# A change to a kernel

A Trainium2 kernel in raw Bass. Each change is traced through the code before it is run; then its result is given, and at the end why.

## The inputs

From the reference program:

~~~python
kernel_name = 'mk_conv_attn_hybrid_d2_conv_nchw256_r4_91917a'
~~~

The reference program's inputs, by name, type and shape:

~~~text
x: float32 [32, 64, 32, 32]
L0_conv_info_w: float32 [16, 64]
L0_conv_info_b: float32 [16]
L0_conv_mask_w: float32 [16, 64]
L0_conv_mask_b: float32 [16]
L0_conv_out_w: float32 [64, 256]
L0_conv_out_b: float32 [64]
L1_attn_Wq: float32 [64, 64]
L1_attn_Wk: float32 [64, 64]
L1_attn_Wv: float32 [64, 64]
L1_attn_Wm: float32 [64, 64]
L1_attn_W1: float32 [128, 128]
L1_attn_W2: float32 [128, 64]
L1_attn_g1: float32 [64]
L1_attn_b1: float32 [64]
L1_attn_g2: float32 [64]
L1_attn_b2: float32 [64]
L1_ffn_gate_w: float32 [64, 8]
L1_ffn_gate_b: float32 [8]
L1_ffn_W1: float32 [8, 64, 128]
L1_ffn_b1: float32 [8, 128]
L1_ffn_W2: float32 [8, 128, 64]
L1_ffn_b2: float32 [8, 64]
~~~

## The kernel

This version passes the check below. Parts that the changes do not touch are left out, as marked.

~~~python
from contextlib import ExitStack
import numpy as np
import concourse.bass as bass
from concourse import mybir
F32 = mybir.dt.float32
F32R = mybir.dt.float32r
I32 = mybir.dt.int32
ALU = mybir.AluOpType
ACT = mybir.ActivationFunctionType
AX_X = mybir.AxisListType.X
P = 128
C = 64
IMGS = 32
T = 1024
PAIRS = IMGS // 2
G = 2
GROUPS = PAIRS // G
CH = 512
NCH = T // CH
TB = T // P
IC = 16
E = 8
# ... lines 23 to 25 left out
CH_UNITS = 2 * EP * 2
US = G * CH_UNITS
VW = P + 2
LN_EPS = 1e-5
ATT_EPS = 1e-6
LNS = 4
# ... lines 32 to 41 left out
B_IM, B_OUT, G1, B1, G2, B2, B1E, B2E = 0, 1, 2, 3, 4, 5, 8, 16
NREP = 6
NSEL = 2 * EP
NORMS = 2 * TB
FAR = 1e30
# ... lines 47 to 62 stand in the diff
    with ExitStack() as ctx:
        def sb(name, shape, dt=F32):
            return ctx.enter_context(nc.sbuf_tensor(name, shape, dt))
        def sem(name):
            return ctx.enter_context(nc.semaphore(name))
        def sems(name):
            return [sem(f"{name}{g}") for g in range(G)]
        W = sb("W", [P, NW])
        X = sb("X", [P, G, T])
        XB = sb("XB", [P, 2, G, T])
        XN = sb("XN", [P, G, T])
# ... lines 74 to 81 stand in the diff
        RZ = sb("RZ", [P, G, TB, HEADS])
        SM = sb("SM", [P, 4, G, NORMS])
        H = sb("H", [P, 2, 2, CH])
        ACC = sb("ACC", [P, G, 2, T])
        TM = sb("TM", [P, 2, CH])
        CW = sb("CW", [P, 2, CH])
        WMC = sb("WMC", [P, P])
        W2C = sb("W2C", [P, C])
        W1G = sb("W1G", [P, HID])
# ... lines 91 to 94 left out
        REP = sb("REP", [P, NREP + NSEL, P], F32R)
        ST = sb("ST", [P, G, 32])
        def psum(name, columns):
            return ctx.enter_context(nc.psum_tensor(name, [P, columns], F32))
        R = [psum(f"R{s}", T) for s in range(G)]
        HP = [psum(f"HP{e}", CH) for e in range(2)]
        YC = [psum(f"YC{k}", CH) for k in range(2)]
        def w(name, rows=slice(0, P)):
            a, n = COLS[name]
            return W[rows, a:a + n]
        def col(k, rows=slice(0, P)):
# ... lines 106 to 108 left out
        def half(c):
            return slice(c * CH, (c + 1) * CH)
        def token_blocks(c):
            return slice(c * TB // NCH, (c + 1) * TB // NCH)
        def img(k):
            return slice(k * C, (k + 1) * C)
        Q = [BIG[:, s, 0, :] for s in range(G)]
        K = [BIG[:, s, 1, :] for s in range(G)]
        V = [BIG[:, s, 2:4, :].rearrange("p a t -> p (a t)")[:, 0:TB * VW].rearrange("p (j c) -> p j c", c=VW)
             for s in range(G)]
        U = [[BIG[:, s, k, :] for k in range(2)] for s in range(G)]
        HA = [[BIG[:, s, 2 + k, :] for k in range(2)] for s in range(G)]
# ... lines 121 to 133 left out
        im_act = sem("im_act")
        hl_high = sem("hl_high")
        hl_done = sem("hl_done")
        rep_ps = sem("rep_ps")
# ... lines 138 to 140 left out
        oc_act = sem("oc_act")
# ... lines 142 to 170 left out
        x2_done = sem("x2_done")
        xf_done = sem("xf_done")
        sp_high = sem("sp_high")
        sp_low = sem("sp_low")
        s_in = sems("s_in")
        gate_ps = sem("gate_ps")
        lg_done = sem("lg_done")
        lg_shifted = sem("lg_shifted")
        gate_exp = sem("gate_exp")
        cw_done = sem("cw_done")
        cwt_ps = sem("cwt_ps")
        cwt_done = sem("cwt_done")
# ... lines 183 to 186 left out
        cwb_done = sem("cwb_done")
        y_ps = sem("y_ps")
        comb_done = sem("comb_done")
        acc_done = sem("acc_done")
        fin_ps = sem("fin_ps")
        fin_done = sem("fin_done")
        out_done = sems("out_done")
# ... lines 194 to 199 stand in the diff
            if c is None:
                return (n - 1) * G + s + 1
            return ((n - 1) * G + s) * NCH + c + 1
        LAST = NCH - 1
        def unit(u):
            return u // CH_UNITS, u // (2 * EP) % 2, u // 2 % EP, u % 2
        ADDS = US // EP * (EP - 1)
# ... lines 207 to 232 stand in the diff
            sp.dma_start(W[:, :], wpack).then_inc(w_in, 16)
            sp.dma_start(BIG[:, 0, 0, :], w1e).then_inc(w_in, 16)
            sp.dma_start(BIG[:, 0, 1:3, :].rearrange("p a t -> p (a t)")[:, 0:(NREP + NSEL) * P],
# ... lines 236 to 242 stand in the diff
                        for k in range(2):
                            sp.dma_start(U[s][k][0:C, :], XN[img(k), s, :]).then_inc(u_in[s], 16)
                            sp.dma_start(U[s][k][C:P, :], T2[img(k), s, :]).then_inc(u_in[s], 16)
                def next_input():
                    if isinstance(a, int) and a == GROUPS - 1:
                        return
                    for s in range(G):
                        sp.wait_ge(xs_done, nth(a + 1, s))
                        sp.dma_start(X[:, s, :], xd[a * G + G + s]).then_inc(x_in[s], 16)
                def expert_input():
                    for s in range(G):
                        sp.wait_ge(sp_low, nth(a + 1, s, LAST))
                        for k in range(2):
                            sp.dma_start(S[0:C, par, s, k, :].bitcast(F32), XN[img(k), s, :])\
                                .then_inc(s_in[s], 16)
                            sp.dma_start(S[C:P, par, s, k, :].bitcast(F32), T2[img(k), s, :])\
                                .then_inc(s_in[s], 16)
                def gate_weights():
                    sp.wait_ge(cwt_done, a + 1)
                    for s in range(G):
                        for part in range(2):
                            sp.dma_start(CT[16 * part:16 * part + 16, par, s, :].bitcast(F32),
                                         CHL[:, s, part, :]).then_inc(ct_in[s], 16)
# ... lines 266 to 277 stand in the diff
        def _(pe):
            mm = nc.tensor.matmul
            pe.wait_ge(w_in, 48)
            mm(R[0][:, 0:P], w("wm_t"), w("center"), start=True, stop=True)
# ... lines 282 to 291 stand in the diff
                        pe.wait_ge(gn_done, nth(a + 1, s))
                        mm(R[s][0:C, half(c)], w("wim"), XN[:, s, half(c)], start=True, stop=True).then_inc(im_ps, 1)
                def replicate(n):
# ... lines 295 to 305 stand in the diff
                        for h in range(2):
                            for k in range(2):
                                last = mm(R[s][img(k), half(c)], w("ow")[:, C * h:C * h + C],
                                          BIG[:, s, 2 * k + h, half(c)], start=(h == 0), stop=(h == 1))
                        last.then_inc(oc_ps, 1)
                def blocks(c):
                    return range(c * TB // NCH, (c + 1) * TB // NCH)
                def tokens(s, c, src):
                    for j in blocks(c):
                        last = nc.tensor.transpose(R[s][:, P * j:P * j + P], src[:, s, P * j:P * j + P], w("ident"))
                    return last
# ... lines 317 to 322 stand in the diff
                        pe.wait_ge(ln_tok, nth(a * LNS + k, s, c))
                        tokens(s, c, T1).then_inc(ln_back, 1)
                def query():
                    for s, c in PIECES:
                        pe.wait_ge(xb_part, nth(a + 1, s, c))
                        mm(R[s][:, half(c)], w("wq"), XN[:, s, half(c)], start=True, stop=True).then_inc(qk_ps, 1)
                def by_token(s, c, src, weights):
                    for j in blocks(c):
                        last = mm(R[s][:, P * j:P * j + P], src[:, s, P * j:P * j + P], weights,
                                  start=True, stop=True)
                    return last
                def key():
# ... lines 335 to 337 left out
                def value():
# ... lines 339 to 341 left out
                def key_value():
                    for s in range(G):
                        pe.wait_ge(v_done, nth(a + 1, s, LAST))
                        pe.wait_ge(ones_set, nth(a + 1, s))
                        for j in range(TB):
                            last = mm(R[s][:, 0:VW], K[s][:, P * j:P * j + P], V[s][:, j, :],
                                      start=(j == 0), stop=(j == TB - 1))
                        last.then_inc(kv_ps, 1)
                def denominator():
                    for s in range(G):
                        pe.wait_ge(kv_done, nth(a + 1, s))
                        for j in range(TB):
                            last = mm(R[s][:, HEADS * j:HEADS * j + HEADS], Q[s][:, P * j:P * j + P], KS[:, s, :],
                                      start=True, stop=True)
                        last.then_inc(den_ps, 1)
                def numerator():
                    for s, c in PIECES:
                        if c == 0:
                            pe.wait_ge(den_eps, nth(a + 1, s))
                        for j in blocks(c):
                            last = mm(R[s][:, P * j:P * j + P], Q[s][:, P * j:P * j + P], KVM[:, s, :],
                                      start=True, stop=True)
                        last.then_inc(num_ps, 1)
                def attended():
# ... lines 366 to 368 left out
                def message():
                    for s, c in PIECES:
                        pe.wait_ge(att_done, nth(a + 1, s, c))
                        by_token(s, c, T1, WMC[:, :]).then_inc(ln_ps, 1)
# ... lines 373 to 380 left out
                def hidden_out():
                    for s, c in PIECES:
                        pe.wait_ge(h_done, nth(a * 2 + 2, s, c))
                        for k in range(2):
                            last = mm(R[s][img(k), half(c)], W2C[:, :], HA[s][k][:, half(c)],
                                      start=True, stop=True)
                        last.then_inc(y2_ps, 1)
                def tokens_3():
                    for s, c in PIECES:
                        pe.wait_ge(y2_done, nth(a + 1, s, c))
                        tokens(s, c, T1).then_inc(ln_ps, 1)
# ... lines 392 to 397 stand in the diff
                        pe.wait_ge(xf_done, nth(a + 1, s, c))
                        for j in blocks(c):
                            last = mm(R[s][:, 2 * E * j:2 * E * (j + 1)], T1[:, s, P * j:P * j + P], w("gw"),
                                      start=True, stop=True)
                        if c == LAST:
# ... lines 403 to 410 stand in the diff
                    if u % CH_UNITS == 0:
                        pe.wait_ge(s_in[s], g * 64 + 64)
                    for e in range(2):
                        ex = 2 * ep + e
                        mm(HP[e][:, :], WEH[:, ex, :], S[:, p, s, k, half(c)], start=True, stop=False)
                        mm(HP[e][:, :], WEL[:, ex, :], S[:, p, s, k, half(c)], start=False, stop=True)\
                            .then_inc(l1_ps, 1)
                def gate_weights(u):
                    s, k, ep, c = unit(u)
                    if u % CH_UNITS == 0:
                        pe.wait_ge(ct_in[s], b * 32 + 32)
                    if u >= 2 or not (isinstance(b, int) and b == 0):
                        pe.wait_ge(comb_done, b * US + u - 1)
                    mm(YC[u % 2][:, :], REP[:, NREP + k * EP + ep, :], CT[:, 1 - par, s, half(c)],
                       start=True, stop=True).then_inc(cwb_ps, 1)
                def expert(u):
                    s, k, ep, c = unit(u)
                    if u == 0:
                        gate_weights(0)
                    pe.wait_ge(gelu_done, (b * US + u + 1) * 2)
                    if u + 1 < US:
                        hidden_layers(b, 1 - par, u + 1)
                        gate_weights(u + 1)
                    pe.wait_ge(cwb_done, b * US + u + 1)
                    for e in range(2):
                        ex = 2 * ep + e
                        last = mm(YC[u % 2][img(e), :], w("w2e")[:, C * ex:C * ex + C], H[:, u % 2, e, :],
                                  start=True, stop=True)
                    last.then_inc(y_ps, 1)
# ... lines 440 to 454 stand in the diff
                    "low_1": lambda: replicate(4), "high_1": lambda: replicate(5),
                    "conv_out": conv_out, "centre_1": centre_1,
                    "features_1": lambda: features(1),
                    "query": query, "key": key, "value": value, "key_value": key_value,
                    "denominator": denominator, "numerator": numerator, "attended": attended,
                    "message": message, "features_2": lambda: features(2),
                    "hidden_0": lambda: hidden(0), "hidden_1": lambda: hidden(1),
                    "hidden_out": hidden_out, "tokens_3": tokens_3,
                    "features_3": lambda: features(3), "centre_4": centre_4,
# ... lines 464 to 471 stand in the diff
            act.wait_ge(w_in, 48)
# ... lines 473 to 480 stand in the diff
                        f(T1[0:32, s, half(c)], R[s][0:32, half(c)], ACT.Relu, bias=col(B_IM, slice(0, 32)))
                        f(T1[32:64, s, half(c)], R[s][32:64, half(c)], ACT.Tanh, bias=BT[32:64, :], scale=0.5)\
                            .then_inc(im_act, 1)
                def info(k):
                    for s, c in PIECES:
                        act.wait_ge(rep_ps, nth(a * NREP + 3 * k + 1, s, c))
                        f(T2[:, s, half(c)], R[s][:, half(c)], ACT.Copy).then_inc(ir_done, 1)
                def conv_out():
                    for s, c in PIECES:
                        act.wait_ge(oc_ps, nth(a + 1, s, c))
                        f(T1[:, s, half(c)], R[s][:, half(c)], ACT.Relu, bias=col(B_OUT), scale=0.5).then_inc(oc_act, 1)
                def square(k):
                    for s, c in PIECES:
                        act.wait_ge(ln_ps, nth(a * LNS + k, s, c))
                        f(T2[:, s, half(c)], R[s][:, half(c)], ACT.Square).then_inc(ln_sq, 1)
                def features_1():
# ... lines 497 to 504 stand in the diff
                    for s, c in PIECES:
                        act.wait_ge(xf_done, nth(a + 1, s, c))
                        f(XR[:, s, half(c)], T1[:, s, half(c)], ACT.Copy).then_inc(sp_high, 1)
                def copy_out(ready, n, dst, done):
# ... lines 509 to 511 left out
                def exponential(n):
                    for s, c in PIECES:
                        act.wait_ge(qk_ps, nth(a * 2 + n, s, c))
                        f(T1[:, s, half(c)], R[s][:, half(c)], ACT.Exp).then_inc(qk_exp, 1)
                def value():
# ... lines 517 to 524 left out
                def exponential_of_gates():
                    act.wait_ge(lg_shifted, a + 1)
                    f(gt(1), gt(0), ACT.Exp).then_inc(gate_exp, 1)
                def gelu(g, u):
                    ep = unit(u)[2]
                    for e in range(2):
                        act.wait_ge(l1_ps, (g * US + u) * 2 + e + 1)
                        f(H[:, u % 2, e, :], HP[e][:, :], ACT.Gelu, bias=col(B1E + 2 * ep + e))\
                            .then_inc(gelu_done, 1)
                def gate_weights(u):
                    if u >= 2 or not (isinstance(b, int) and b == 0):
                        act.wait_ge(comb_done, b * US + u - 1)
                    act.wait_ge(cwb_ps, b * US + u + 1)
                    f(CW[:, u % 2, :], YC[u % 2][:, :], ACT.Copy).then_inc(cwb_done, 1)
                def expert(u):
                    if u == 0:
                        gate_weights(0)
# ... lines 542 to 548 stand in the diff
                    "attended": lambda: copy_out(att_ps, a + 1, T1, att_done),
                    "message": lambda: square(2),
                    "features_2": lambda: copy_out(ln_back, a * LNS + 2, T2, msg_norm),
                    "hidden_0": lambda: hidden(0), "hidden_1": lambda: hidden(1),
                    "hidden_out": lambda: copy_out(y2_ps, a + 1, T1, y2_done),
# ... lines 554 to 565 stand in the diff
                        nc.gpsimd.tensor_tensor(XB[:, par, s, :], XB[:, par, s, :], X[:, s, :], ALU.add)\
                            .then_inc(xs_done, 1)
                def expert(u):
                    s, k, ep, c = unit(u)
                    if ep:
# ... lines 571 to 578 stand in the diff
            dve.wait_ge(w_in, 48)
            raw = BIG[:, 0, 0, :].rearrange("p (e h) -> p e h", h=HID)
            v.tensor_copy(WEH[:, :, :], raw).then_inc(dve_prep, 1)
            v.tensor_copy(REP[:, :, :], BIG[:, 0, 1:3, :].rearrange("p a t -> p (a t)")
# ... lines 583 to 585 left out
            v.tensor_scalar(W1G[:, :], w("w1"), col(G1), None, ALU.mult).then_inc(dve_prep, 1)
            dve.wait_ge(prep_pe, 1)
            v.tensor_copy(WMC[:, :], R[0][:, 0:P]).then_inc(dve_prep, 1)
            v.tensor_copy(W2C[:, :], R[0][:, CH:CH + C]).then_inc(dve_prep, 1)
            v.tensor_copy(BH[:, :], R[1][:, 0:1]).then_inc(dve_prep, 1)
# ... lines 591 to 603 stand in the diff
                    for _ in range(3):
                        link(v.tensor_tensor(t, y, y, ALU.mult))
                        link(v.tensor_tensor(t, t, hz, ALU.mult))
                        link(v.scalar_tensor_tensor(out=y, in0=t, scalar=-1.5, in1=y, op0=ALU.add, op1=ALU.mult))
                def channel_stats():
                    for s in range(G):
                        dve.wait_ge(x_in[s], a * 16 + 16)
                        for c in range(NCH):
                            ins = v.bn_stats(ST[:, s, 6 * c:6 * c + 6], X[:, s, half(c)])
                        ins.then_inc(gn_part, 1)
# ... lines 614 to 617 left out
                def group_stats():
# ... lines 619 to 623 left out
                    for s in range(G):
                        dve.wait_ge(gn_dev, nth(a + 1, s))
                        v.scalar_tensor_tensor(out=SM[:, 0, s, 0:1], in0=ST[:, s, 14:15], scalar=ST[:, s, 14:15],
                                               in1=R[s][:, 1:2], op0=ALU.mult, op1=ALU.add).then_inc(gn_var, 1)
                    dve.wait_ge(gn_var, nth(a + 1, G - 1))
                    link(v.tensor_scalar(SM[:, 1, :, 0:1], SM[:, 0, :, 0:1], LN_EPS, 0.5, ALU.add, ALU.mult))
# ... lines 630 to 644 stand in the diff
                        if h == 0:
                            dve.wait_ge(ir_done, nth(a * 2 + k + 1, s, c))
                        dve.wait_ge(rep_ps, nth(a * NREP + 3 * k + h + 2, s, c))
                        v.scalar_tensor_tensor(out=BIG[:, s, 2 * k + h, half(c)], in0=R[s][:, half(c)], scalar=1.0,
                                               in1=T2[:, s, half(c)], op0=ALU.add, op1=ALU.mult)\
                            .then_inc(prod_done, 1)
                def conv_out():
                    for s, c in PIECES:
                        dve.wait_ge(oc_act, nth(a + 1, s, c))
# ... lines 654 to 657 left out
                def norms(t):
                    return t.rearrange("p (n c) -> p n c", c=C)
                def some_norms(c):
                    return slice(c * NORMS // NCH, (c + 1) * NORMS // NCH)
                def squares(k):
                    for s, c in PIECES:
                        dve.wait_ge(ln_sq, nth(a * LNS + k, s, c))
                        v.reduce_sum(SM[:, 0, s, some_norms(c)], norms(T2[:, s, half(c)]), AX_X).then_inc(ln_stat, 1)
                def rstd(k):
                    dve.wait_ge(ln_stat, nth(a * LNS + k, G - 1, LAST))
# ... lines 668 to 674 stand in the diff
                                        SM[:, 3, s, some_norms(c)].unsqueeze(2)
                                        .broadcast_to([P, NORMS // NCH, C]), ALU.mult).then_inc(ln_tok, 1)
                def elu_plus_one(n, dst):
                    for s, c in PIECES:
                        dve.wait_ge(qk_exp, nth(a * 2 + n, s, c))
                        v.tensor_scalar(T1[:, s, half(c)], T1[:, s, half(c)], 1.0, None, ALU.min).then_inc(qk_min, 1)
                    for s, c in PIECES:
                        dve.wait_ge(qk_min, nth(a * 2 + n, s, c))
                        v.scalar_tensor_tensor(out=dst[s][:, half(c)], in0=R[s][:, half(c)], scalar=0.0, in1=T1[:, s, half(c)],
                                               op0=ALU.max, op1=ALU.add).then_inc(qk_done, 1)
                def key_value():
# ... lines 686 to 691 left out
                def denominator():
                    for s in range(G):
                        dve.wait_ge(den_ps, nth(a + 1, s))
                        v.tensor_scalar(RZ[:, s, :, :], R[s][:, 0:TB * HEADS].rearrange("p (j h) -> p j h", h=HEADS),
                                        ATT_EPS, None, ALU.add).then_inc(den_eps, 1)
                    for s in range(G):
                        dve.wait_ge(den_eps, nth(a + 1, s))
                        v.reciprocal(RZ[:, s, :, :], RZ[:, s, :, :]).then_inc(den_done, 1)
                def numerator():
                    for s, c in PIECES:
# ... lines 702 to 704 left out
                        v.tensor_tensor(T2[:, s, half(c)].rearrange("p (h d) -> p h d", d=HD),
                                        R[s][:, half(c)].rearrange("p (h d) -> p h d", d=HD),
                                        RZ[:, s, token_blocks(c), :].rearrange("p j h -> p (j h)").unsqueeze(2)
                                        .broadcast_to([P, TB * HEADS // NCH, HD]), ALU.mult).then_inc(msg_done, 1)
                def features_3():
                    for s, c in PIECES:
                        if c == 0:
                            dve.wait_ge(xs_done, nth(a + 1, s))
                        dve.wait_ge(ln_back, nth(a * LNS + 3, s, c))
                        v.scalar_tensor_tensor(out=XB[:, par, s, half(c)], in0=R[s][:, half(c)], scalar=col(G2),
                                               in1=XB[:, par, s, half(c)], op0=ALU.mult, op1=ALU.add)\
                            .then_inc(x2_done, 1)
                def features_4():
                    for s, c in PIECES:
# ... lines 719 to 765 stand in the diff
                    ins.then_inc(ct_high, 1)
                    dve.wait_ge(ct_high, a + 1)
                    for s in range(G):
                        ins = v.tensor_tensor(CHL[:, s, 1, :], R[s][:, 0:P], CHL[:, s, 0, :], ALU.subtract)
                    ins.then_inc(cwt_done, 1)
                def expert(u):
                    s, k, ep, c = unit(u)
                    if ep and adds(u - 1):
                        dve.wait_ge(acc_done, b * ADDS + adds(u - 1))
                    dve.wait_ge(y_ps, b * US + u + 1)
                    dve.wait_ge(cwb_done, b * US + u + 1)
                    dst = TM[:, u % 2, :] if ep else ACC[:, s, k, half(c)]
                    v.scalar_tensor_tensor(out=dst, in0=YC[u % 2][:, :], scalar=col(B2E + ep), in1=CW[:, u % 2, :],
# ... lines 779 to 805 stand in the diff
    f = lambda n: np.asarray(inputs[n])
    wp = np.zeros((P, NW), np.float32)
    def put(name, a, rows=0, at=0):
        a = np.atleast_2d(a)
        c = COLS[name][0] + at
        wp[rows:rows + a.shape[0], c:c + a.shape[1]] = a
    info, mask, ow = f("L0_conv_info_w"), f("L0_conv_mask_w"), f("L0_conv_out_w")
    wm, w1, w2 = f("L1_attn_Wm"), f("L1_attn_W1"), f("L1_attn_W2")
    centre = np.eye(C, dtype=np.float32) - np.float32(1 / C)
# ... lines 815 to 841 left out
    put("gb", np.broadcast_to(np.tile(f("L1_ffn_gate_b"), 2 * TB), (P, 2 * TB * E)))
# ... lines 843 to 867 left out
~~~

## The check

Each version is built for the chip and then run in the instruction-level simulator with its race detector on. The run must end, and the outputs must be finite and agree with the reference within bounds. A version can fail by a data race, a semaphore race, a deadlock, NaN or inf, wrong values, a read of memory that it has not written, or a refusal by the build. The simulator fills memory that was never written with NaN and refuses most reads of bytes that still belong to an earlier tile. The race detector takes semaphore waits and drains, with what follows from them, as order. Queue order serves between TensorE's matmuls and transposes, except in the row-tile case below; on another engine it does not order a compute instruction's write after an earlier compute instruction's read, whatever the distance. It also counts as data races, when nothing orders them, two engines on one PSUM bank and 32-partition quadrant, reads included; two matmuls from different row tiles of one tiling mode into one bank and quadrant; and two Pool instructions in which different Q7 cores both read or both write the same 16 partitions, the cores being counted from each operand's start partition. A wait on an engine's compute instruction covers its earlier compute instructions. Most reads of SBUF or PSUM bytes last written under another tensor's name are refused, padding included.

## Change 1, to the kernel above

~~~diff
--- before.py
+++ after.py
@@ -47,16 +47,22 @@
 HEADS = P // HD
 RSQRT_GUESS = float(0x5F3759DF - 0x400000 - 0x80000000)
 SCHEDULE = [
-    ("channel_stats", 1), ("group_stats", 1), ("group_norm", 0), ("info_mask", 1), ("info_0", 1),
-    ("low_0", 1), ("high_0", 1), ("info_1", 1), ("low_1", 1), ("high_1", 0), ("conv_out", 1),
-    ("centre_1", 1), ("rstd_1", 1), ("norm_1", 1), ("features_1", 1), ("query", 1), ("key", 1),
-    ("value", 0), ("key_value", 0), ("denominator", 1), ("numerator", 0), ("attended", 0),
-    ("message", 1), ("rstd_2", 1), ("norm_2", 0), ("features_2", 1), ("hidden_0", 0), ("hidden_1", 0),
-    ("hidden_out", 0), ("tokens_3", 1), ("rstd_3", 1), ("norm_3", 1), ("features_3", 1), ("centre_4", 1),
-    ("rstd_4", 1), ("norm_4", 1), ("features_4", 1), ("gates", 1), ("gate_exp", 1), ("finish_0", 0),
-    ("choose_1", 1), ("choose_2", 1), ("gate_rows", 1), ("first_unit", 0), ("finish_1", 0),
+    ("channel_stats", 1), ("gates", 1), ("group_stats", 0), ("gate_exp", 1), ("group_norm", 0),
+    ("choose_1", 1), ("info_mask", 1), ("choose_2", 1), ("gate_rows", 0),
+    ("info_0", 1), ("low_0", 1), ("first_unit", 0), ("high_0", 1), ("info_1", 1), ("low_1", 1), ("high_1", 0),
+    ("conv_out", 1), ("finish_1", 0),
+    ("centre_1", 1), ("rstd_1", 1), ("norm_1_0", 0), ("norm_1_1", 1), ("features_1", 1), ("query", 1),
+    ("key", 1), ("value", 0), ("key_value", 0), ("denominator", 1), ("numerator", 0), ("attended", 0),
+    ("message", 1), ("rstd_2", 1), ("norm_2_0", 0), ("norm_2_1", 1), ("features_2", 1), ("hidden_0", 0),
+    ("hidden_1", 0), ("hidden_out", 1), ("tokens_3", 1), ("rstd_3", 1), ("norm_3_0", 0), ("norm_3_1", 1),
+    ("features_3", 1), ("finish_0", 0), ("centre_4", 1), ("rstd_4", 1), ("norm_4_0", 0), ("norm_4_1", 1),
+    ("features_4", 1),
 ]
+CHAIN_STEPS = (1 + LNS) * 11
+ROUTER_STEPS = 14
+ROUTER = ("gates", "gate_exp", "choose_1", "choose_2", "gate_rows", "first_unit")
 assert sum(n for _, n in SCHEDULE) == US
+TAIL = sum(n for _, n in SCHEDULE[:[name for name, _ in SCHEDULE].index("first_unit")])
 def build(nc, x, wpack, w1e, reps, out):
     xd = x.rearrange("(n two) c t -> n (two c) t", two=2)
     od = out.rearrange("(n two) c t -> n (two c) t", two=2)
@@ -74,8 +80,10 @@
         T1 = sb("T1", [P, G, T])
         T2 = sb("T2", [P, G, T])
         BIG = sb("BIG", [P, G, 4, T])
+        IM = sb("IM", [P, G, T], F32R)
         S = sb("S", [P, 2, G, 2, T], F32R)
         CT = sb("CT", [P, 2, G, T], F32R)
+        RT = sb("RT", [P, G, 5 * P + NORMS])
         CHL = sb("CHL", [P, G, 2, P])
         KVM = sb("KVM", [P, G, P])
         KS = sb("KS", [P, G, HEADS])
@@ -194,6 +202,7 @@
         ones_set = sem("ones_set")
         dve_prep = sem("dve_prep")
         chain = sem("chain")
+        router = sem("router")
         ct_high = sem("ct_high")
         PIECES = [(s, c) for s in range(G) for c in range(NCH)]
         def nth(n, s, c=None):
@@ -207,26 +216,46 @@
         def adds(u):
             return u // (2 * EP) * 2 * (EP - 1) + max(u % (2 * EP) - 2, 0)
         def gt(k):
-            return T1[:, :, P * k:P * k + P]
+            return RT[:, :, P * k:P * k + P]
         def rows(t):
             return t.rearrange("p g (r e) -> p g r e", e=E)
-        def groups(eng, run, apart=0):
-            run(0, None, 0)
-            run(1, 0, 1)
+        def turn(a, b, c, par, parts):
+            stages, started, left = {}, None, None
+            if c is not None:
+                ends, left = parts(None, c, 1 - par)
+                stages["finish_1"] = ends.get("finish_1")
+            if b is not None:
+                ends, started = parts(None, b, par)
+                stages["finish_0"] = ends.get("finish_0")
+                router, _ = parts(b, None, 1 - par)
+                stages.update((name, router.get(name)) for name in ROUTER)
+            if a is not None:
+                dense, _ = parts(a, None, par)
+                stages.update((name, f) for name, f in dense.items()
+                              if name not in ROUTER and not name.startswith("finish"))
+            u = US - TAIL
+            for name, units in SCHEDULE:
+                if stages.get(name):
+                    stages[name]()
+                if name == "first_unit":
+                    u, left = 0, started
+                for _ in range(units if left else 0):
+                    left(u)
+                    u += 1
+                if not left:
+                    u += units
+        def turns(eng, parts, apart=0):
+            turn(0, None, None, 0, parts)
+            turn(1, 0, None, 1, parts)
             with eng.Fori(0, GROUPS // 2 - 1 - apart) as i:
-                run(i * 2 + 2, i * 2 + 1, 0)
-                run(i * 2 + 3, i * 2 + 2, 1)
+                turn(i * 2 + 2, i * 2 + 1, i * 2, 0, parts)
+                turn(i * 2 + 3, i * 2 + 2, i * 2 + 1, 1, parts)
             for a in range(GROUPS - 2 * apart, GROUPS):
-                run(a, a - 1, a % 2)
-            run(None, GROUPS - 1, 0)
-        def interleave(a, b, stages, expert):
-            u = 0
-            for name, units in SCHEDULE:
-                if name in stages and (b if name.startswith("finish") else a) is not None:
-                    stages[name]()
-                for _ in range(units if b is not None else 0):
-                    expert(u)
-                    u += 1
+                turn(a, a - 1, a - 2, a % 2, parts)
+            turn(None, GROUPS - 1, GROUPS - 2, 0, parts)
+            turn(None, None, GROUPS - 1, 1, parts)
+        def exists(g):
+            return not isinstance(g, int) or 0 <= g < GROUPS
         block = ctx.enter_context(nc.Block())
         @block.sync
         def _(sp):
@@ -236,7 +265,7 @@
                          reps).then_inc(w_in, 16)
             for s in range(G):
                 sp.dma_start(X[:, s, :], xd[s]).then_inc(x_in[s], 16)
-            def run(a, b, par):
+            def parts(a, b, par):
                 def message_norm():
                     for s in range(G):
                         sp.wait_ge(msg_norm, nth(a + 1, s, LAST))
@@ -266,12 +295,10 @@
                 def store(s):
                     sp.wait_ge(fin_done, (b * G + s + 1) * NCH)
                     sp.dma_start(od[b * G + s], XB[:, 1 - par, s, :]).then_inc(out_done[s], 16)
-                def expert(u):
-                    pass
-                interleave(a, b, {"features_1": next_input, "features_2": message_norm,
+                return {"features_1": next_input, "features_2": message_norm,
                                   "features_4": expert_input, "gate_rows": gate_weights, "finish_0": lambda: store(0),
-                                  "finish_1": lambda: store(1)}, expert)
-            groups(sp, run, apart=1)
+                                  "finish_1": lambda: store(1)}, lambda u: None
+            turns(sp, parts, apart=1)
             for s in range(G):
                 sp.wait_ge(out_done[s], GROUPS * 16)
         @block.tensor
@@ -282,10 +309,12 @@
             mm(R[0][:, CH:CH + C], w("w2_t"), w("center")[:, 0:C], start=True, stop=True)
             mm(R[1][:, 0:1], w("w1"), col(B1), start=True, stop=True).then_inc(prep_pe, 1)
             pe.wait_ge(prep_done, 1)
-            def run(a, b, par):
+            def parts(a, b, par):
                 def group_stats():
                     for s in range(G):
                         pe.wait_ge(gn_stat, nth(a + 1, s))
+                        if exists(a - 1):
+                            pe.wait_ge(lg_done, nth(a, s))
                         mm(R[s][:, 0:2], w("pairavg"), ST[:, s, 12:14], start=True, stop=True).then_inc(gn_avg, 1)
                 def info_mask():
                     for s, c in PIECES:
@@ -295,11 +324,13 @@
                     for s, c in PIECES:
                         if n == 0:
                             pe.wait_ge(hl_done, nth(a + 1, s, c))
+                            if exists(a - 1):
+                                pe.wait_ge(cwt_done, a)
                         elif n % 3 == 1:
                             pe.wait_ge(ir_done, nth(a * 2 + n // 3 + 1, s, c))
                         else:
                             pe.wait_ge(prod_done, nth(a * 4 + (n + 1) // 3 + n // 3, s, c))
-                        mm(R[s][:, half(c)], REP[:, n, :], S[:, par, s, 0, half(c)], start=True, stop=True).then_inc(rep_ps, 1)
+                        mm(R[s][:, half(c)], REP[:, n, :], IM[:, s, half(c)], start=True, stop=True).then_inc(rep_ps, 1)
                 def conv_out():
                     for s, c in PIECES:
                         pe.wait_ge(prod_done, nth(a * 4 + 4, s, c))
@@ -317,6 +348,8 @@
                 def centre_1():
                     for s, c in PIECES:
                         pe.wait_ge(x1_done, nth(a + 1, s, c))
+                        if exists(a - 2):
+                            pe.wait_ge(fin_done, nth(a - 1, 1, LAST))
                         by_token(s, c, X, w("center")).then_inc(ln_ps, 1)
                 def features(k):
                     for s, c in PIECES:
@@ -392,6 +425,8 @@
                 def centre_4():
                     for s, c in PIECES:
                         pe.wait_ge(x2_done, nth(a + 1, s, c))
+                        if exists(a - 1):
+                            pe.wait_ge(fin_done, nth(a, 0, LAST))
                         by_token(s, c, XB[:, par, :, :], w("center")).then_inc(ln_ps, 1)
                 def gates():
                     for s, c in PIECES:
@@ -403,8 +438,10 @@
                             last.then_inc(gate_ps, 1)
                 def gate_rows():
                     pe.wait_ge(cw_done, a + 1)
-                    for s in range(G):
-                        last = nc.tensor.transpose(R[s][:, 0:P], T1[:, s, 0:P], w("ident"))
+                    if exists(a + 1):
+                        pe.wait_ge(im_act, nth(a + 2, G - 1, LAST))
+                    for s in range(G):
+                        last = nc.tensor.transpose(R[s][:, 0:P], RT[:, s, 0:P], w("ident"))
                     last.then_inc(cwt_ps, 1)
                 def hidden_layers(g, p, u):
                     s, k, ep, c = unit(u)
@@ -440,15 +477,13 @@
                 def finish(s):
                     pe.wait_ge(comb_done, b * US + (s + 1) * CH_UNITS)
                     pe.wait_ge(acc_done, b * ADDS + adds((s + 1) * CH_UNITS))
-                    if a is not None and s == 0:
-                        pe.wait_ge(xf_done, nth(a + 1, G - 1, LAST))
+                    if exists(b + 1 + s):
+                        pe.wait_ge(oc_act if s else x2_done, nth(b + 2 + s, 0, LAST))
                     for c in range(NCH):
-                        if s:
-                            pe.wait_ge(fin_done, b * G * NCH + c + 1)
                         for k in range(2):
-                            last = mm(R[c][img(k), CH:T], w("fold"), ACC[:, s, k, half(c)], start=True, stop=True)
+                            last = mm(R[0][img(k), half(c)], w("fold"), ACC[:, s, k, half(c)], start=True, stop=True)
                         last.then_inc(fin_ps, 1)
-                interleave(a, b, {
+                return {
                     "group_stats": group_stats, "info_mask": info_mask,
                     "info_0": lambda: replicate(0), "low_0": lambda: replicate(1),
                     "high_0": lambda: replicate(2), "info_1": lambda: replicate(3),
@@ -464,8 +499,8 @@
                     "features_4": lambda: features(4), "gates": gates, "gate_rows": gate_rows,
                     "first_unit": lambda: hidden_layers(a, par, 0),
                     "finish_0": lambda: finish(0), "finish_1": lambda: finish(1),
-                }, expert)
-            groups(pe, run)
+                }, expert
+            turns(pe, parts)
         @block.scalar
         def _(act):
             f = nc.scalar.activation
@@ -473,8 +508,7 @@
             f(BT[:, :], col(B_IM), ACT.Copy, scale=0.5).then_inc(prep_split, 1)
             act.wait_ge(prep_done, 1)
             act.wait_ge(prep_split, 1)
-            def run(a, b, par):
-                first = b is None or (isinstance(b, int) and b == 0)
+            def parts(a, b, par):
                 def info_mask():
                     for s, c in PIECES:
                         act.wait_ge(im_ps, nth(a + 1, s, c))
@@ -497,8 +531,8 @@
                     for s, c in PIECES:
                         act.wait_ge(ln_back, nth(a * LNS + 1, s, c))
                         f(XN[:, s, half(c)], R[s][:, half(c)], ACT.Copy)
-                        if c == 0 and not first:
-                            act.wait_ge(out_done[s], b * 16)
+                        if c == 0 and exists(a - 2):
+                            act.wait_ge(out_done[s], a * 16 - 16)
                         f(XB[:, par, s, half(c)], R[s][:, half(c)], ACT.Identity, bias=col(B2)).then_inc(xb_part, 1)
                 def features_4():
                     copy_out(ln_back, a * LNS + 4, T1, xf_done)
@@ -542,7 +576,7 @@
                     if u + 1 < US:
                         gelu(b, u + 1)
                         gate_weights(u + 1)
-                interleave(a, b, {
+                return {
                     "info_mask": info_mask, "info_0": lambda: info(0), "info_1": lambda: info(1),
                     "conv_out": conv_out, "centre_1": lambda: square(1), "features_1": features_1,
                     "query": lambda: exponential(1), "key": lambda: exponential(2), "value": value,
@@ -554,12 +588,12 @@
                     "tokens_3": lambda: square(3), "centre_4": lambda: square(4),
                     "features_4": features_4,
                     "gate_exp": exponential_of_gates, "first_unit": lambda: gelu(a, 0),
-                }, expert)
-            groups(act, run)
+                }, expert
+            turns(act, parts)
         @block.gpsimd
         def _(pool):
             nc.gpsimd.memset(CT[:, :, :, :].bitcast(F32), 0.0).then_inc(ct_zero, 1)
-            def run(a, b, par):
+            def parts(a, b, par):
                 def residual():
                     for s in range(G):
                         pool.wait_ge(xb_part, nth(a + 1, s, LAST))
@@ -571,8 +605,8 @@
                         pool.wait_ge(comb_done, b * US + u + 1)
                         acc = ACC[:, s, k, half(c)]
                         nc.gpsimd.tensor_tensor(acc, TM[:, u % 2, :], acc, ALU.add).then_inc(acc_done, 1)
-                interleave(a, b, {"features_1": residual}, expert)
-            groups(pool, run)
+                return {"features_1": residual}, expert
+            turns(pool, parts)
         @block.vector
         def _(dve):
             v = nc.vector
@@ -591,13 +625,14 @@
             dve.wait_ge(dve_prep, 7)
             dve.wait_ge(ct_zero, 1)
             v.memset(ST[:, 0, 30:31], 0.0).then_inc(prep_done, 1)
-            chain_steps = [0]
-            def run(a, b, par):
-                steps = [0]
-                def link(ins):
-                    steps[0] += 1
-                    ins.then_inc(chain, 1)
-                    dve.wait_ge(chain, a * chain_steps[0] + steps[0])
+            def parts(a, b, par):
+                steps = {chain: 0, router: 0}
+                def link(ins, signal=chain, per_group=CHAIN_STEPS):
+                    steps[signal] += 1
+                    ins.then_inc(signal, 1)
+                    dve.wait_ge(signal, a * per_group + steps[signal])
+                def rlink(ins):
+                    link(ins, router, ROUTER_STEPS)
                 def rsqrt(n):
                     hz, t, y = (SM[:, k, :, 0:n] for k in (1, 2, 3))
                     link(v.tensor_scalar(y.bitcast(I32), hz.bitcast(I32), -0.5, RSQRT_GUESS, ALU.mult, ALU.add))
@@ -630,15 +665,17 @@
                     rsqrt(1)
                 def group_norm():
                     for s in range(G):
+                        if exists(a - 1):
+                            dve.wait_ge(s_in[s], a * 64)
                         v.tensor_scalar(XN[:, s, :], X[:, s, :], R[s][:, 0:1], SM[:, 3, s, 0:1],
                                         ALU.subtract, ALU.mult).then_inc(gn_done, 1)
                 def info_mask():
                     for s, c in PIECES:
                         dve.wait_ge(im_act, nth(a + 1, s, c))
-                        high = S[0:C, par, s, 0, half(c)]
+                        high = IM[0:C, s, half(c)]
                         v.tensor_copy(high, T1[0:C, s, half(c)]).then_inc(hl_high, 1)
                         dve.wait_ge(hl_high, nth(a + 1, s, c))
-                        v.tensor_tensor(S[C:P, par, s, 0, half(c)], T1[0:C, s, half(c)], high.bitcast(F32),
+                        v.tensor_tensor(IM[C:P, s, half(c)], T1[0:C, s, half(c)], high.bitcast(F32),
                                         ALU.subtract).then_inc(hl_done, 1)
                 def product(k, h):
                     for s, c in PIECES:
@@ -668,7 +705,6 @@
                     link(v.tensor_scalar(SM[:, 1, :, :], SM[:, 0, :, :], 0.5 / C, 0.5 * LN_EPS,
                                          ALU.mult, ALU.add))
                     rsqrt(NORMS)
-                    scale(0)
                 def scale(s):
                     for c in range(NCH):
                         v.tensor_tensor(norms(T1[:, s, half(c)]), norms(R[s][:, half(c)]),
@@ -719,47 +755,46 @@
                         dve.wait_ge(sp_high, nth(a + 1, s, c))
                         v.tensor_tensor(T2[:, s, half(c)], T1[:, s, half(c)], XN[:, s, half(c)], ALU.subtract)\
                             .then_inc(sp_low, 1)
-                best = T1[:, :, 6 * P:6 * P + 2 * TB]
+                best = RT[:, :, 5 * P:5 * P + NORMS]
                 def per_token(t):
                     return t.unsqueeze(3).broadcast_to([P, G, 2 * TB, E])
                 def first_largest(values, chosen):
-                    link(v.scalar_tensor_tensor(out=chosen, in0=values, scalar=0.0, op0=ALU.is_equal, op1=ALU.mult,
+                    rlink(v.scalar_tensor_tensor(out=chosen, in0=values, scalar=0.0, op0=ALU.is_equal, op1=ALU.mult,
                                                 in1=w("rank").unsqueeze(1).broadcast_to([P, G, P])))
-                    link(v.reduce_max(best, rows(chosen), AX_X))
-                    link(v.tensor_tensor(rows(chosen), rows(chosen), per_token(best), ALU.is_equal))
+                    rlink(v.reduce_max(best, rows(chosen), AX_X))
+                    rlink(v.tensor_tensor(rows(chosen), rows(chosen), per_token(best), ALU.is_equal))
                 def below_largest(t):
-                    link(v.reduce_max(best, rows(t), AX_X))
+                    rlink(v.reduce_max(best, rows(t), AX_X))
                     return v.tensor_tensor(rows(t), rows(t), per_token(best), ALU.subtract)
                 def gates():
-                    dve.wait_ge(sp_low, nth(a + 1, G - 1, LAST))
                     for s in range(G):
                         dve.wait_ge(gate_ps, nth(a + 1, s))
-                        v.tensor_tensor(T1[:, s, 0:P], R[s][:, 0:P], w("gb"), ALU.add).then_inc(lg_done, 1)
+                        v.tensor_tensor(RT[:, s, 0:P], R[s][:, 0:P], w("gb"), ALU.add).then_inc(lg_done, 1)
                     dve.wait_ge(lg_done, nth(a + 1, G - 1))
                     below_largest(gt(0)).then_inc(lg_shifted, 1)
                 def choose_1():
                     dve.wait_ge(lg_shifted, a + 1)
                     first_largest(gt(0), gt(2))
-                    link(v.scalar_tensor_tensor(out=gt(3), in0=gt(2), scalar=-FAR, in1=gt(0),
+                    rlink(v.scalar_tensor_tensor(out=gt(3), in0=gt(2), scalar=-FAR, in1=gt(0),
                                                 op0=ALU.mult, op1=ALU.add))
                 def choose_2():
-                    link(below_largest(gt(3)))
+                    rlink(below_largest(gt(3)))
                     first_largest(gt(3), gt(4))
-                    link(v.tensor_tensor(gt(2), gt(2), gt(4), ALU.add))
+                    rlink(v.tensor_tensor(gt(2), gt(2), gt(4), ALU.add))
                     dve.wait_ge(gate_exp, a + 1)
-                    link(v.tensor_tensor(gt(2), gt(2), gt(1), ALU.mult))
-                    link(v.reduce_sum(best, rows(gt(1)), AX_X))
-                    link(v.reciprocal(best, best))
+                    rlink(v.tensor_tensor(gt(2), gt(2), gt(1), ALU.mult))
+                    rlink(v.reduce_sum(best, rows(gt(1)), AX_X))
+                    rlink(v.reciprocal(best, best))
                     for s in range(G):
                         for k in range(2):
                             ins = v.tensor_tensor(
-                                T1[:, s, k * C:k * C + C].rearrange("p (e j) -> p j e", e=E),
-                                T1[:, s, 2 * P:3 * P].rearrange("p (j k e) -> p j k e", k=2, e=E)[:, :, k, :],
+                                RT[:, s, k * C:k * C + C].rearrange("p (e j) -> p j e", e=E),
+                                RT[:, s, 2 * P:3 * P].rearrange("p (j k e) -> p j k e", k=2, e=E)[:, :, k, :],
                                 best[:, s, :].rearrange("p (j k) -> p j k", k=2)[:, :, k].unsqueeze(2)
                                 .broadcast_to([P, TB, E]), ALU.mult)
                     ins.then_inc(cw_done, 1)
                 def gate_rows():
-                    chain_steps[0] = steps[0]
+                    assert steps[router] == ROUTER_STEPS
                     dve.wait_ge(cwt_ps, a + 1)
                     for s in range(G):
                         ins = v.tensor_copy(CHL[:, s, 0, :].bitcast(F32R), R[s][:, 0:P])
@@ -779,27 +814,27 @@
                                            op0=ALU.add, op1=ALU.mult).then_inc(comb_done, 1)
                 def finish(s):
                     for c in range(NCH):
-                        dve.wait_ge(fin_ps, (b * G + s) * NCH + c + 1)
+                        dve.wait_ge(fin_ps, nth(b + 1, s, c))
                         x = XB[:, 1 - par, s, half(c)]
-                        v.tensor_tensor(x, R[c][:, CH:T], x, ALU.add).then_inc(fin_done, 1)
-                interleave(a, b, {
+                        v.tensor_tensor(x, R[0][:, half(c)], x, ALU.add).then_inc(fin_done, 1)
+                return {
                     "channel_stats": channel_stats, "group_stats": group_stats, "group_norm": group_norm,
                     "info_mask": info_mask,
                     "low_0": lambda: product(0, 0), "high_0": lambda: product(0, 1),
                     "low_1": lambda: product(1, 0), "high_1": lambda: product(1, 1),
                     "conv_out": conv_out,
-                    "centre_1": lambda: squares(1), "rstd_1": lambda: rstd(1), "norm_1": lambda: scale(1),
+                    "centre_1": lambda: squares(1), "rstd_1": lambda: rstd(1), "norm_1_0": lambda: scale(0), "norm_1_1": lambda: scale(1),
                     "query": lambda: elu_plus_one(1, Q), "key": lambda: elu_plus_one(2, K),
                     "key_value": key_value, "denominator": denominator, "numerator": numerator,
-                    "message": lambda: squares(2), "rstd_2": lambda: rstd(2), "norm_2": lambda: scale(1),
-                    "tokens_3": lambda: squares(3), "rstd_3": lambda: rstd(3), "norm_3": lambda: scale(1),
+                    "message": lambda: squares(2), "rstd_2": lambda: rstd(2), "norm_2_0": lambda: scale(0), "norm_2_1": lambda: scale(1),
+                    "tokens_3": lambda: squares(3), "rstd_3": lambda: rstd(3), "norm_3_0": lambda: scale(0), "norm_3_1": lambda: scale(1),
                     "features_3": features_3,
-                    "centre_4": lambda: squares(4), "rstd_4": lambda: rstd(4), "norm_4": lambda: scale(1),
+                    "centre_4": lambda: squares(4), "rstd_4": lambda: rstd(4), "norm_4_0": lambda: scale(0), "norm_4_1": lambda: scale(1),
                     "features_4": features_4, "gates": gates,
                     "choose_1": choose_1, "choose_2": choose_2, "gate_rows": gate_rows,
                     "finish_0": lambda: finish(0), "finish_1": lambda: finish(1),
-                }, expert)
-            groups(dve, run)
+                }, expert
+            turns(dve, parts)
 def kernel(**inputs):
     import concourse.bacc as bacc
     from concourse.bass_utils import run_bass_kernel_spmd
~~~

### Trace

1. The hunks, in order.
- SCHEDULE is reordered, and TAIL, CHAIN_STEPS and ROUTER_STEPS are added.
- `IM` (8 KiB per partition) and `RT` (2·656·4 = 5248 B) are new, as is semaphore `router`.
- `gt` moves from T1 to RT.
- `turn`/`turns` run dense group a, router group b=a-1 and tail experts of c=a-2.
- SP: stores are split over turns.
- PE: added waits are `lg_done`, `cwt_done`, `fin_done`, `im_act`, `x2_done`/`oc_act`. `replicate` reads IM, and `finish` uses R[0] only.
- ACT: the `out_done` wait is rewritten.
- Pool: wrapper only.
- DVE: `rlink`, an `s_in` wait, IM writes, split scales, and `finish` on R[0].

2. Do the units add up? Units before `first_unit`: channel_stats, gates, gate_exp, choose_1, info_mask, choose_2, info_0, low_0 = 8 = TAIL. The whole list gives 12 up to conv_out, 18 at key, 24 at hidden_out, 28 at features_3 and 32 at features_4. US = 2·16 = 32. Group g runs units 0..23 in turn g+1 and 24..31 in turn g+2, before group g+1's unit 0. So `comb_done`, `y_ps`, `l1_ps` and `cwb_ps` still count in sequence.

3. Trips. GROUPS = 8. Turns are (0,-,-), (1,0,-), loop (2,1,0)..(7,6,5), (-,7,6), (-,-,7). SP's loop stops at a=5 and then takes integers 6 and 7, so `next_input` returns at 7. Parity: c is built with 1-par, so `XB[:, 1 - par...]` is XB[par], c's own parity. b is built with par and gets 1-par. The router gets `parts(b, None, 1 - par)`, hence CT and S of b's parity. Last turn: c=7, par 1, giving XB[:, 1]. Indices agree.

4. Chain values. `rsqrt` has 1+9 = 10 links; `group_stats` and each `rstd` have 11, so 5·11 = 55 = CHAIN_STEPS. Router: gates 1, choose_1 3+1 = 4, choose_2 2+3+1+1+1+1 = 9, total 14. `turn`'s local name `router` does not touch the semaphore seen in DVE's `parts`. Both match.

5. Does R[s] bank 0 collide between router and dense work? In turn a, PE `gates` waits `xf_done`, after which ACT has left R. DVE reads R and raises `lg_done`. `group_stats` waits `lg_done` nth(a,s), which for a=2, s=1 is 4, exactly group 1's. `info_mask` waits `gn_done`, past DVE's read. `gate_rows` of b waits `im_act` nth(b+2,1,LAST), meaning all of dense a. `replicate(0)` waits `hl_done` and `cwt_done` ≥ a, which is b+1. The Trainium skill's PSUM page makes bank and quadrant the unit of collision, and these waits cover each handover.

6. `finish_1(c)` writes both banks of R[0] after conv_out. The wait is `oc_act` nth(c+3,0,LAST), dense a, s=0, so ACT has read both halves. `centre_1` waits `fin_done` nth(a-1,1,LAST); for a=2 that is 4, and finishes of group 0 give 2 (s=0) plus 2 (s=1) = 4. `finish_0(b)` waits `x2_done` nth(b+2,0,LAST), and `centre_4` waits `fin_done` nth(a,0,LAST); for a=2 that is 6, as counted. `fin_ps` follows the same order, because finish_1 stands before finish_0 in SCHEDULE.

7. What holds finish when no dense group exists? In turn (-,7,6), `exists(8)` is false, and DVE read R[0][:,0:P] in `gate_rows` of 7. PE waits `comb_done` ≥ 6·32+32 = 224. Unit 31 of group 6 is issued on DVE at low_0, after gate_rows, and a wait covers earlier instructions of that engine. For finish_0(7), `comb_done` 7·32+16 covers unit 15, later than DVE's finish_1(6) (after unit 3). For finish_1(7), unit 31 comes after finish_0(7). All held.

8. ACC has no second copy. Can a new group overwrite it too soon? At finish_1(c), b has done units 0..3, which are s=0 only. ACC[:,1] is next written at b's unit 16, after DVE waited on `fin_ps` of finish_1. ACC[:,0] of b is read after 20 units, and DVE waits on that `fin_ps` before the next group's unit 0. `acc_done` for finish: adds(32) = 24 = ADDS. No overlap.

9. XN and T2 while the expert DMAs read them. DVE `group_norm` waits `s_in[s]` ≥ a·64, four DMAs of 16 per group, so group a-1's are complete. As the Trainium skill's DMA page says, only the full count means landed, and later increments wait for `sp_low` of a, behind this wait. T2 is next written by ACT `info(0)` after `rep_ps`, behind `hl_done`, behind both `s_in` waits. T1: ACT info_mask waits `im_ps`, behind PE's gates reads and DVE's features_4.

10. XB reuse. ACT waits `out_done[s]` ≥ (a-1)·16. For a=2, the s=0 store came in turn 1 and the s=1 store at finish_1 of turn 2, before `features_1` on every queue. The next increment of `out_done[0]` comes after finish_0(b), which follows `x2_done` of a and therefore this ACT wait. No ambiguous count and no cycle.

11. S, CT and CHL. The S[par] DMA of group a waits `sp_low` of a; DVE has by then waited `y_ps` of c's unit 31. CT of b's parity was last read by group a-3's unit 31 in turn a-1, and `cwt_done` comes later on DVE. CHL of the previous group was consumed when PE waited `ct_in[1]` at unit 16, before this `cwt_ps`. H, HP and YC across the group change: PE waited on the last `gelu_done`, and `comb_done` b·US-1 protects YC[0] and CW[0].

12. New buffers. IM rows 0..63 and 64..127 are written by DVE before `hl_done`, as F32R. Its two SBUF inputs both start in quadrant 0. IM is next overwritten after DVE waited the sixth `rep_ps` of the previous group. RT: gt(0) is written before exp and before the chooses; gt(1) comes from ACT behind `gate_exp`; best lies at 640..655, inside 656. The RT rewrite follows `cwt_ps`. SBUF growth is 13.1 KiB; NW and some lines are left out, so the total cannot be formed.

13. Deadlock check by stage. Every engine walks one SCHEDULE, and each added wait names an earlier stage or turn: lg_done from gates, im_act from info_mask, oc_act from conv_out, x2_done from features_3. Split scales leave R untouched, since PE experts use only HP and YC.

14. Forecast: no fault follows from the printed lines. The riskiest new access is finish writing R[0] in turn (-,7,6) with no dense wait, closed by `pe.wait_ge(comb_done, b * US + (s + 1) * CH_UNITS)`. Residual doubt lies in the SBUF total and the omitted lines.

Verdict before the run: it passes the check (chance of passing: 82 in 100).

### Result

The version failed with a data race.

~~~text
RaceCondition: Single-core race (core 0)
WRITE(TM) without proper synchronization with prior op READ(TM) which is Pool instruction #33, but this WRITE is only synchronized with Pool instructions through #32.
Prior Instruction I-6442 :  PL TensorTensor wait:S[comb_done]>=R[Pool_tmp_6439] out=[dt.float32@ACC_set+3072:[[4096, 128], [1, 512]]] in=[dt.float32@TM_set:[[1024, 128], [1, 512]], dt.float32@ACC_set+3072:[[4096, 128], [1, 512]]] op=AluOpType.add  update:S[acc_done]++1
Current Instruction I-7922 : DVE TensorScalarPtr wait:S[cwb_done]>=R[DVE_tmp_7918] out=[dt.float32@TM_set:[[1024, 128], [1, 512]]] in=[dt.float32@YC0_set:[[512, 128], [1, 512]], dt.float32@W_set+2465:[[2480, 128], [1, 1]], dt.float32@CW_set:[[1024, 128], [1, 512]]] op0=AluOpType.add reverse0=False op1=AluOpType.mult reverse1=False apply_transpose=False is_tensor_scalar_addr=False is_scalar_tensor_tensor=True is_tensor_tensor_scan=False negate_second_output=False  update:S[comb_done]++1
~~~

## Trying a fix

`ACC_set+3072` (s=1, k=1, c=0) and TM offset 0 make the Pool read the add of unit 26, 28 or 30. DVE's unit 31 waited for `adds(30)` = 22, the adds through unit 29; unit 30's is the next, matching #32 against #33. The next group's unit 2 writes TM[:, 0, :], but `adds(1)` = 0 skips its wait; `adds(2)` = 0 does the same for unit 3 and TM[:, 1, :]. Before, `finish_1` preceded unit 0, and PE's `acc_done` wait reached DVE through `fin_ps`. The new SCHEDULE places ("finish_1", 0) after ("conv_out", 1), behind units 0 to 3. A repair must order the preceding group's last adds before units 2 and 3. The existing wait does so if kept for every later group; moving finish_1 would undo the overlap.

~~~diff
--- before.py
+++ after.py
@@ -806,5 +806,5 @@
                 def expert(u):
                     s, k, ep, c = unit(u)
-                    if ep and adds(u - 1):
+                    if ep and (adds(u - 1) or exists(b - 1)):
                         dve.wait_ge(acc_done, b * ADDS + adds(u - 1))
                     dve.wait_ge(y_ps, b * US + u + 1)
~~~

Units 2 and 3 now wait for `acc_done` ≥ b·24, covering units 30 and 31 of the preceding group; group 0 still skips. No cycle follows: Pool's unit-31 add needs `comb_done` of an earlier DVE instruction, and Pool reaches it before `features_1`. Its later increments follow the counted ones in Pool's order. CW, H and ACC handovers recount correctly. The remaining risk is a fault later in the steady turns that this race hid, chiefly around R[0]. Chance of passing: 84 in 100.

The patched version passed the check.

The pass confirms that ordering units 2 and 3 behind the preceding group's adds removes the race, and the check finds no second fault behind it; the patched version was not run on a chip. The patch cures the fault. Unit 2 now waits for one add more than its slot needs, unit 31's beside unit 30's, so that much overlap between Pool and DVE is given up. The new SCHEDULE stays whole.

## Why change 1 failed

The deciding rule is the check's: between engines, only semaphore waits and drains, with what follows from them, count as order. Before the change, the end of the group supplied that order; the guard in `expert` never had to. The Trainium skill's architecture page calls unsynchronised access by parallel engines a real hazard. A chip could lose unit 30's contribution if Pool lagged by several units; not run.

The trace in hindsight. Step 11 went wrong by omission. "H, HP and YC across the group change" are checked, and CW[0] too, but the other two-slot buffer, `TM`, is never visited. Step 8 finds that `finish_1` comes after b's units 0..3, then asks only what this means for ACC.

The guard, the DVE line `dst = TM[:, u % 2, :] if ep` and Pool's read of `TM[:, u % 2, :]` are all printed. Evaluating `adds` at 1 and 2 would have shown the missing wait. Step 13 looked only for waits that could block, not for an order that the moved stage used to supply.

Step 14's forecast that no fault follows from the printed lines is false, and it named another access as riskiest. Step 2's unit count holds, and step 8's `adds(32)` = 24 is the count that the patched version relies on.

To carry over. When a change moves a stage that ends one group past the first units of the next, list every buffer reused across the group boundary and evaluate each guard at the first units. A guard that is skipped when its count is 0 may have relied on the moved stage's waits.
